# Rescheduling the hand-over from routing to the first expert block: last fold item, first transposes, filler matmuls and two gathers

A Trainium2 kernel in raw Bass, reviewed for correctness before it was run.

## The reference

~~~python
import numpy as np
import jax
import jax.numpy as jnp
def _softmax(x, axis=-1):
    return jax.nn.softmax(x, axis=axis)
def _gelu(x):
    return jax.nn.gelu(x, approximate=True)
def _silu(x):
    return jax.nn.silu(x)
def _sigmoid(x):
    return jax.nn.sigmoid(x)
def _layernorm(x, axis=-1, eps=1e-05):
    m = jnp.mean(x, axis=axis, keepdims=True)
    v = jnp.var(x, axis=axis, keepdims=True)
    return (x - m) / jnp.sqrt(v + eps)
def _scatter_add(tgt, idx, src, axis=0):
    return tgt.at[idx].add(src)
def _segment_sum(src, seg, n):
    return jax.ops.segment_sum(src, seg, n)
kernel_name = 'mk_adaln_ffn_d2_seqx_r8_36c87a'
def setup_inputs(seed: int=0):
    np.random.seed(seed)
    _w = jnp.asarray
    def _rec_inputs():
        import jax
        import jax.numpy as jnp
        _rk = jax.random.key(seed)
        x = -7.109e-05 + 0.9999 * jax.random.normal(jax.random.fold_in(_rk, 1), (128, 32, 256), jnp.float32)
        _lenS = 32 - jax.random.randint(jax.random.fold_in(_rk, 7), (128,), 0, max(1, 32 // 4) + 1, jnp.int32)
        _lenS2 = 32 - jax.random.randint(jax.random.fold_in(_rk, 8), (128,), 0, max(1, 32 // 4) + 1, jnp.int32)
        itok_B_0_7 = jax.random.randint(jax.random.fold_in(_rk, 11), (128,), 0, 8, jnp.int32)
        return (x, itok_B_0_7)
    x, itok_B_0_7 = _rec_inputs()
    def _L0_cond_setup():
        import jax, jax.numpy as jnp
        import numpy as np
        B, C, D, T, N_SUBJECTS = (128, 32, 32, 256, 8)
        key = jax.random.key(seed)
        kx, ks, kw = jax.random.split(key, 3)
        x = jax.random.normal(kx, (B, C, T), dtype=jnp.float32)
        subjects = jax.random.randint(ks, (B,), 0, N_SUBJECTS, dtype=jnp.int64)
        weights = jax.random.normal(kw, (N_SUBJECTS, C, D), dtype=jnp.float32) * (1.0 / C ** 0.5)
        return {'x': x, 'subjects': subjects, 'weights': weights}
    _L0_cond_all = _L0_cond_setup()
    _L0_cond_in = {k: v for k, v in _L0_cond_all.items() if k in ('weights',)}
    del _L0_cond_all
    def _L0_ffn_setup():
        import jax, jax.numpy as jnp
        import numpy as np
        B, T, D, E, H = (4, 256, 256, 4, 1024)
        TOPK = 2
        CAPACITY_FACTOR = 1
        key = jax.random.key(seed)
        k0, k1, k2, k3 = jax.random.split(key, 4)
        x = jax.random.normal(k0, (B, T, D), dtype=jnp.float32)
        Wg = jax.random.normal(k1, (D, E), dtype=jnp.float32) * 0.02
        bg = jnp.zeros((E,), dtype=jnp.float32)
        W1 = jax.random.normal(k2, (E, D, H), dtype=jnp.float32) * (1.0 / np.sqrt(D))
        W2 = jax.random.normal(k3, (E, H, D), dtype=jnp.float32) * (1.0 / np.sqrt(H))
        return {'x': x, 'Wg': Wg, 'bg': bg, 'W1': W1, 'W2': W2}
    _L0_ffn_all = _L0_ffn_setup()
    _L0_ffn_in = {k: v for k, v in _L0_ffn_all.items() if k in ('Wg', 'bg', 'W1', 'W2')}
    del _L0_ffn_all
    def _L1_cond_setup():
        import jax, jax.numpy as jnp
        import numpy as np
        def _lora_linear(x, W, A, B, adapter_indices):
            base = jnp.einsum('bsd,df->bsf', x, W)
            Ai = A[adapter_indices]
            Bi = B[adapter_indices]
            lora = jnp.einsum('bsr,brf->bsf', jnp.einsum('bsd,bdr->bsr', x, Ai), Bi)
            return base + lora
        key = jax.random.key(seed)
        ks = jax.random.split(key, 10)
        H, I, N, R = (256, 1024, 8, 16)
        B, S = (4, 256)
        std_h = 1.0 / np.sqrt(H)
        std_i = 1.0 / np.sqrt(I)
        x = jax.random.normal(ks[0], (B, S, H), dtype=jnp.float32)
        adapter_indices = jax.random.randint(ks[1], (B,), 0, N, dtype=jnp.int32)
        Wg = jax.random.normal(ks[2], (H, I), dtype=jnp.float32) * std_h
        Wu = jax.random.normal(ks[3], (H, I), dtype=jnp.float32) * std_h
        Wd = jax.random.normal(ks[4], (I, H), dtype=jnp.float32) * std_i
        Ag = jax.random.normal(ks[5], (N, H, R), dtype=jnp.float32) * std_h
        Bg = jnp.zeros((N, R, I), dtype=jnp.float32) + 0.01
        Au = jax.random.normal(ks[6], (N, H, R), dtype=jnp.float32) * std_h
        Bu = jnp.zeros((N, R, I), dtype=jnp.float32) + 0.01
        Ad = jax.random.normal(ks[7], (N, I, R), dtype=jnp.float32) * std_i
        Bd = jnp.zeros((N, R, H), dtype=jnp.float32) + 0.01
        return {'x': x, 'Wg': Wg, 'Wu': Wu, 'Wd': Wd, 'Ag': Ag, 'Bg': Bg, 'Au': Au, 'Bu': Bu, 'Ad': Ad, 'Bd': Bd, 'adapter_indices': adapter_indices}
    _L1_cond_all = _L1_cond_setup()
    _L1_cond_in = {k: v for k, v in _L1_cond_all.items() if k in ('Wg', 'Wu', 'Wd', 'Ag', 'Bg', 'Au', 'Bu', 'Ad', 'Bd')}
    del _L1_cond_all
    def _L1_ffn_setup():
        import jax, jax.numpy as jnp
        import numpy as np
        key = jax.random.key(seed)
        k1, k2, k3, k4 = jax.random.split(key, 4)
        B, S, D_IN, D_OUT = (4, 512, 256, 256)
        x = jax.random.normal(k1, (B, S, D_IN), dtype=jnp.float32)
        weight = jax.random.normal(k2, (D_OUT, D_IN), dtype=jnp.float32) * 0.02
        scale_weight = jax.random.uniform(k3, (D_OUT,), dtype=jnp.float32, minval=0.5, maxval=1.5)
        bias = jax.random.normal(k4, (D_OUT,), dtype=jnp.float32) * 0.02
        return {'x': x, 'weight': weight, 'scale_weight': scale_weight, 'bias': bias}
    _L1_ffn_all = _L1_ffn_setup()
    _L1_ffn_in = {k: v for k, v in _L1_ffn_all.items() if k in ('weight', 'scale_weight', 'bias')}
    del _L1_ffn_all
    return {'x': x, 'itok_B_0_7': itok_B_0_7, 'L0_cond_weights': _L0_cond_in['weights'], 'L0_ffn_Wg': _L0_ffn_in['Wg'], 'L0_ffn_bg': _L0_ffn_in['bg'], 'L0_ffn_W1': _L0_ffn_in['W1'], 'L0_ffn_W2': _L0_ffn_in['W2'], 'L1_cond_Wg': _L1_cond_in['Wg'], 'L1_cond_Wu': _L1_cond_in['Wu'], 'L1_cond_Wd': _L1_cond_in['Wd'], 'L1_cond_Ag': _L1_cond_in['Ag'], 'L1_cond_Bg': _L1_cond_in['Bg'], 'L1_cond_Au': _L1_cond_in['Au'], 'L1_cond_Bu': _L1_cond_in['Bu'], 'L1_cond_Ad': _L1_cond_in['Ad'], 'L1_cond_Bd': _L1_cond_in['Bd'], 'L1_ffn_weight': _L1_ffn_in['weight'], 'L1_ffn_scale_weight': _L1_ffn_in['scale_weight'], 'L1_ffn_bias': _L1_ffn_in['bias']}
def reference(x, itok_B_0_7, L0_cond_weights, L0_ffn_Wg, L0_ffn_bg, L0_ffn_W1, L0_ffn_W2, L1_cond_Wg, L1_cond_Wu, L1_cond_Wd, L1_cond_Ag, L1_cond_Bg, L1_cond_Au, L1_cond_Bu, L1_cond_Ad, L1_cond_Bd, L1_ffn_weight, L1_ffn_scale_weight, L1_ffn_bias):
    import jax
    import jax.numpy as jnp
    def _L0_cond_ref(x, subjects, weights):
        import jax, jax.numpy as jnp
        import numpy as np
        B, C, D, T, N_SUBJECTS = (128, 32, 32, 256, 8)
        w = weights[subjects]
        out = jnp.einsum('bct,bcd->bdt', x, w)
        return out
    def _L0_ffn_ref(x, Wg, bg, W1, W2):
        import jax, jax.numpy as jnp
        import numpy as np
        B, T, D, E, H = (4, 256, 256, 4, 1024)
        TOPK = 2
        CAPACITY_FACTOR = 1
        Bq, Tq, Dq = x.shape
        N = Bq * Tq
        capacity = int(N * CAPACITY_FACTOR / E)
        flat_x = x.reshape(N, Dq)
        logits = flat_x @ Wg + bg
        top_vals, top_idx = jax.lax.top_k(logits, TOPK)
        sparse = jnp.full_like(logits, -jnp.inf)
        sparse = sparse.at[jnp.arange(N)[:, None], top_idx].set(top_vals)
        probs = jax.nn.softmax(sparse, axis=-1)
        out = jnp.zeros_like(flat_x)
        for i in range(E):
            assigned = (top_idx == i).any(axis=-1)
            score = jnp.where(assigned, probs[:, i], -jnp.inf)
            sel_p, sel_idx = jax.lax.top_k(score, capacity)
            p = jnp.where(jnp.isfinite(sel_p), sel_p, 0.0)[:, None]
            tok = flat_x[sel_idx]
            h = jax.nn.gelu(tok @ W1[i], approximate=False)
            y = h @ W2[i] * p
            out = out.at[sel_idx].add(y)
        return out.reshape(Bq, Tq, Dq)
    def _L1_cond_ref(x, Wg, Wu, Wd, Ag, Bg, Au, Bu, Ad, Bd, adapter_indices):
        import jax, jax.numpy as jnp
        import numpy as np
        def _lora_linear(x, W, A, B, adapter_indices):
            base = jnp.einsum('bsd,df->bsf', x, W)
            Ai = A[adapter_indices]
            Bi = B[adapter_indices]
            lora = jnp.einsum('bsr,brf->bsf', jnp.einsum('bsd,bdr->bsr', x, Ai), Bi)
            return base + lora
        gate = _lora_linear(x, Wg, Ag, Bg, adapter_indices)
        up = _lora_linear(x, Wu, Au, Bu, adapter_indices)
        h = jax.nn.silu(gate) * up
        return _lora_linear(h, Wd, Ad, Bd, adapter_indices)
    def _L1_ffn_ref(x, weight, scale_weight, bias):
        import jax, jax.numpy as jnp
        import numpy as np
        w = weight * scale_weight[:, None]
        out = jnp.einsum('bsi,oi->bso', x, w) + bias
        return out
    x = x + _L0_ffn_ref(_L0_cond_ref(x, itok_B_0_7, L0_cond_weights), L0_ffn_Wg, L0_ffn_bg, L0_ffn_W1, L0_ffn_W2)
    x = x + _L1_ffn_ref(_L1_cond_ref(x, L1_cond_Wg, L1_cond_Wu, L1_cond_Wd, L1_cond_Ag, L1_cond_Bg, L1_cond_Au, L1_cond_Bu, L1_cond_Ad, L1_cond_Bd, itok_B_0_7), L1_ffn_weight, L1_ffn_scale_weight, L1_ffn_bias)
    return x
_drawn_inputs = setup_inputs
def setup_inputs(seed=0):
    import zlib
    import numpy as np
    out = dict(_drawn_inputs(seed))
    spreads = {'L0_ffn_bg': (0.0, 0.1),
     'L1_cond_Bg': (0.009999999776482582, 0.6),
     'L1_cond_Bu': (0.009999999776482582, 0.6),
     'L1_cond_Bd': (0.009999999776482582, 0.6)}
    factors = {'L1_cond_Ag': 6.321, 'L1_cond_Au': 6.276, 'L1_cond_Ad': 6.232, 'L1_ffn_bias': 3.367}
    for name, (base, spread) in spreads.items():
        noise = np.random.default_rng([zlib.crc32(name.encode()), seed]).standard_normal(out[name].shape)
        drawn = base * np.exp(spread * noise) if base else spread * noise
        out[name] = jnp.asarray(drawn.astype(out[name].dtype))
    for name, factor in factors.items():
        out[name] = (out[name] * factor).astype(out[name].dtype)
    return out
~~~

## The kernel before

This version passed the check below.

Parts that the change does not touch are left out, as marked.

~~~python
import concourse.bass as bass
from concourse import mybir
from contextlib import ExitStack
import numpy as np
P = 128
TOK, D, HID = 4096, 256, 1024
G = TOK // P
E, CAP = 4, 1024
EH = E // 2
Q = CAP // P
R2, Q2 = P // 2, 2 * CAP // P
KD, KH = D // P, HID // P
BT = 512
GB = BT // P
NB0, NB1 = E * CAP // BT, TOK // BT
NAD = 8
C = 2
SB = BT // 32
MAGIC = 12582912.0
LOG2E, LN2_HI, LN2_LO = 1.4426950408889634, 0.693145751953125, 1.4286068203094173e-06
EXP_C = [1 / 5040, 1 / 720, 1 / 120, 1 / 24, 1 / 6, 0.5, 1.0]
SEARCH_STEPS, SEARCH_BITS = 10, 3
HIGH_STEPS, LOW_BITS = 5, 15
CAND = 2 ** SEARCH_BITS - 1
SUMS = 4
RANK = 16
PAIR = 2
ROWB = 2 * HID
ROWP = D + E
DEAD = 65536.0
PLAN_BYTES = 9856
F_COLS = {"ident": P, "adapter": NAD, "gate_w": KD * 32, "subj_w": NAD * 32}
F2_COLS = {"cols": 11, "iota": P, "before": P, "restart": 2 * E * G, "behind": E * G, "gate_b": E,
           "scale": D, "out_bias": KD, "steps": HIGH_STEPS * CAND}
I_COLS = {"subj": G, "sample": TOK // 32}
# ... lines 36 to 52 left out
def adaln_moe_lora(nc, A, outT):
    f32, f32r, bf16 = mybir.dt.float32, mybir.dt.float32r, mybir.dt.bfloat16
    i32, u32, i16 = mybir.dt.int32, mybir.dt.uint32, mybir.dt.int16
    ALU, ACT, AX = mybir.AluOpType, mybir.ActivationFunctionType, mybir.AxisListType
    flat_rows = nc.dram_tensor("flat_rows", (TOK + P, ROWP), f32).ap()
    x1_rows = nc.dram_tensor("x1_rows", (TOK + P, D), f32).ap()
    b_rows = nc.dram_tensor("b_rows", (2 * P, ROWB), f32).ap()
    bd_rows = nc.dram_tensor("bd_rows", (2 * P, D), f32).ap()
    ctx = ExitStack()
    with ctx:
# ... lines 63 to 72 left out
        def sem(name):
            return ctx.enter_context(nc.semaphore(name))
# ... lines 75 to 129 left out
        cursor[0] = work_at
        w1, w2 = two("w1", [P, KD, HID]), two("w2", [P, KH, D])
        w1_raw, w2_raw = sb("w1_raw", [P, KD, HID], f32), sb("w2_raw", [P, KH, D], f32)
        pos_r, pos_q = sb("pos_r", [P, E, G, C], bf16), sb("pos_q", [P, E, G, C], bf16)
# ... lines 134 to 155 left out
        XT_PARTS = [(0, 1024), (1024, 1024), (2048, 1024), (3072, BT), (3584, BT)]
# ... lines 157 to 232 left out
        bank = [ctx.enter_context(nc.psum_tensor(f"bank{i}", [P, BT], f32)) for i in range(8)]
# ... lines 234 to 243 left out
        raw1_in, raw2_in = sem("raw1_in"), sem("raw2_in")
        flat_out = sem("flat_out")
        x1_init, spare_out = sem("x1_init"), sem("spare_out")
        zeroed = sem("zeroed")
        z_mm, z_ev, z_tr, z_in, blocks_in = sem("z_mm"), sem("z_ev"), sem("z_tr"), sem("z_in"), sem("blocks_in")
# ... lines 249 to 276 left out
        out_done = [sem(f"out_done{i}") for i in range(2)]
        b_out, packed_in, placed, ids_mm, ids_in = (sem("b_out"), sem("packed_in"), sem("placed"), sem("ids_mm"),
                                                    sem("ids_in"))
        b_in, bd_in = ([sem(f"{n}{i}") for i in range(2)] for n in ("b_in", "bd_in"))
        a_in = sem("a_in")
        def pieces(t):
            n = max(1, 1024 // t.shape[2])
            return [slice(a, min(a + n, t.shape[1])) for a in range(0, t.shape[1], n)]
        def halves(raw, hi, lo, k, n=BT):
            return [(raw[:, k, i:i + n], hi[:, k, i:i + n], lo[:, k, i:i + n]) for i in range(0, lo.shape[2], n)]
        def rows_of(raw, hi, lo, n):
            return [(raw[:, i:i + n, :], hi[:, i:i + n, :], lo[:, i:i + n, :]) for i in range(0, lo.shape[1], n)]
        SPLITS1 = [*(p for r, w in ((wg_raw, wg), (wu_raw, wu)) for k in range(KD) for p in halves(r, *w, k)),
                   *rows_of(a_raw[:, 0:KD, :], *ag, KD), *rows_of(a_raw[:, KD:2 * KD, :], *au, KD),
                   *halves(b_raw[:, :, 0:HID], *bg, 0), *halves(b_raw[:, :, HID:2 * HID], *bu, 0),
                   *rows_of(raw_wd, *wd, 2), *rows_of(raw_bd, *bd, 1)]
        SPLIT_STEPS = [*range(13, 17), *range(21, 25), 29, 30, 31, *range(32, 38), 42, 43]
        assert len(SPLITS1) == len(SPLIT_STEPS)
        ITEMS = G + KH // 2 + 1
        ROWS_FIRST = 12
        ROW_STEPS = [2] * SEARCH_STEPS
        assert ROWS_FIRST + sum(ROW_STEPS) == G and len(ROW_STEPS) == SEARCH_STEPS
        LAST0 = KH * NB0
        STEPS0 = LAST0 + 2 * KH
        MAKE_STEPS = (6, 8, 10, 12)
        def step0(s):
            b = min(max(s // KH - 1, 0), NB0 - 1)
            part = int(KH <= s < 2 * KH or s >= LAST0 + KH)
            n = BT // 2 if b in (0, NB0 - 1) else BT
            return b, s % KH, part, slice(part * n, (part + 1) * n), slice(0, n)
        PLAN_STEPS = [*range(5 * KH + 2, 6 * KH + 2), *range(7 * KH, 8 * KH)]
        WAIT_ROWS, FOLDS_FIRST = 2, 2
        FIRST_BANKS = (6, 7, 4, 5)
        LO_W1, LO_ALL = 2 * KD, 2 * KD + 2
        def parts_before(b):
            return GB + KD * (b - 1) if b else 0
        out_v = outT.rearrange("k p (s n) -> p k s n", n=32)
        def last_stores(queue, side):
            t, n = NB1 - 1, SB // 4
            mine = [[(2 * j + side) * n + i for i in range(n)] for j in range(2)]
            to = [[queue.value_load(sample_at[0:1, t * SB + i:t * SB + i + 1], min_val=0, max_val=TOK // 32 - 1) for i in half]
                  for half in mine]
            for j in range(2):
                queue.wait_ge(out_ev, KD * (NB1 + j))
                for i, s_ in zip(mine[j], to[j]):
                    queue.dma_start(out_v[:, :, bass.ds(s_, 1), :], out_sb[1][:, :, i * 32:(i + 1) * 32].unsqueeze(2)
                                    ).then_inc(out_done[1], 16)
        block = ctx.enter_context(nc.Block())
        @block.sync
        def _(sp):
            xT_v = A["xT"].rearrange("(k p) n -> p k n", p=P)
            x_v = A["x"].rearrange("(g p) d -> p g d", p=P)
            sp.dma_start(pack_i[:, :], A["pack_i"]).then_inc(pack_in, 16)
            sp.dma_start(pack_f[:, :], A["pack_f"]).then_inc(pack_in, 16)
            for i, (at_, n) in enumerate(XT_PARTS):
                sp.dma_start(xT[i][:, :, :], xT_v[:, :, at_:at_ + n]).then_inc(xT_in[i], 16)
            sp.dma_start(pack_f2[:, :], A["pack_f2"]).then_inc(pack2_in, 16)
            sp.wait_ge(xT_in[2], 16)
            for i in range(8):
                sp.dma_start(x_sb[:, i * GB:(i + 1) * GB, 0:D], x_v[:, i * GB:(i + 1) * GB, :]).then_inc(x_in[i], 16)
            sp.wait_ge(x_in[5], 16)
            def load_w1(e):
                sp.dma_start(w1_raw[:, :, :], A["L0_ffn_W1"][e].rearrange("(k p) n -> p k n", p=P)).then_inc(raw0_in, 16)
            def load_w2(e):
                sp.dma_start(w2_raw[:, :, :], A["L0_ffn_W2"][e].rearrange("(k p) n -> p k n", p=P)).then_inc(raw0_in, 16)
            load_w1(0)
            sp.wait_ge(x_in[7], 16)
# ... lines 344 to 346 left out
            for rows, n in ((x1_rows, D), (flat_rows, ROWP)):
                sp.dma_start(rows[TOK:TOK + P, :], zeros[:, 0:n]).then_inc(spare_out, 16)
            wg_v = A["L1_cond_Wg"].rearrange("(k p) n -> p k n", p=P)
            flat_v = flat_rows[0:TOK].rearrange("(p g) d -> p g d", g=G)
            for i in range(8):
                if i == ROWS_FIRST // GB:
                    sp.wait_ge(flat_out, 16 * i)
                sp.wait_ge(rows_in, i + 1)
                sp.dma_start(flat_v[:, i * GB:(i + 1) * GB, :], x_sb[:, i * GB:(i + 1) * GB, :]).then_inc(flat_out, 16)
                if i == ROWS_FIRST // GB - 1:
                    sp.wait_ge(raw0_in, 16)
# ... lines 358 to 377 left out
            for i in range(1, 4):
                init_x1(i)
            load1((b_raw[:, :, 0:HID], A["bg_all"]), (b_raw[:, :, HID:2 * HID], A["bu_all"]), (a_raw[:, 2 * KD:, :], A["ad_all"]),
                  into=raw2_in)
            for e in range(2, E):
                sp.wait_ge(w1_new, KH * (e - 1))
                sp.wait_ge(w2_new, KH * (e - 1))
                load_w1(e)
                load_w2(e)
            sp.wait_ge(lo1, len(SPLITS1))
            for i, part in enumerate(b_all):
                sp.dma_start(b_rows[i * P:(i + 1) * P, :], part[:, 0, 0:ROWB].bitcast(f32)).then_inc(b_out, 16)
                sp.dma_start(bd_rows[i * P:(i + 1) * P, :], part[:, 0, ROWB:].bitcast(f32)).then_inc(b_out, 16)
            for t in range(NB1 - 1):
                sp.wait_ge(out_ev, KD * (t + 1))
                for i in range(SB):
                    s_ = sp.value_load(sample_at[0:1, t * SB + i:t * SB + i + 1], min_val=0, max_val=TOK // 32 - 1)
                    sp.dma_start(out_v[:, :, bass.ds(s_, 1), :], out_sb[t % 2][:, :, i * 32:(i + 1) * 32].unsqueeze(2)
                                 ).then_inc(out_done[t % 2], 16)
            last_stores(sp, 0)
            sp.wait_ge(out_done[0], 16 * SB * NB1 // 2)
            sp.wait_ge(out_done[1], 16 * SB * NB1 // 2)
        @block.gpsimd
        def _(pool):
            pool.memset(zeros[:, :], 0.0).then_inc(zeroed, 1)
            pool.memset(subj_block[:, :, :], 0.0).then_inc(zeroed, 1)
            pool.memset(mix[:, :, :], 0.0).then_inc(zeroed, 1)
            pool.wait_ge(zeroed, 3)
            pool.wait_ge(mix_rows, 1)
            pool.tensor_copy(mix[96:128, :, 96:128], mix_row[96:128, :, :]).then_inc(mixed, 1)
            def gather(b):
                e, half = b // 2, b % 2
                pool.wait_ge(route_out, e + 1)
                if b:
                    pool.wait_ge(xsT, parts_before(b))
                    pool.wait_ge(slot_in, b)
                for q in range(GB):
                    pool.indirect_dma_start(
                        out=xg[:, q, :], out_offset=None, in_=flat_rows[:, :],
                        in_offset=bass.IndirectOffsetOnAxis(ap=slot_row[:, e, half * GB + q:half * GB + q + 1], axis=0),
                    ).then_inc(gathered[q], 16)
            def scatter(b):
                e, half = b // 2, b % 2
                if b:
                    pool.wait_ge(scattered, 16 * GB * b)
                for q in range(GB):
                    pool.wait_ge(y_out, GB * b + q + 1)
                    pool.indirect_dma_start(
                        out=x1_rows[:, :],
                        out_offset=bass.IndirectOffsetOnAxis(ap=slot_row[:, e, half * GB + q:half * GB + q + 1], axis=0),
                        in_=y_sb[half][:, q, :], in_offset=None, compute_op=ALU.add).then_inc(scattered, 16)
            pool.wait_ge(mixed, 4)
            pool.wait_ge(fold_w_in, 48)
            pool.tensor_tensor(wfT_s[:, :, :], wfT[:, :, :], wf_scale.unsqueeze(1).to_broadcast([P, KD, D]),
                               ALU.mult).then_inc(fold_in, 1)
            pool.wait_ge(flat_out, 128)
            pool.wait_ge(spare_out, 32)
            gather(0)
            for b in range(NB0):
                if b + 1 < NB0:
                    gather(b + 1)
                if b == 2:
                    pool.wait_ge(x1_init, 64)
                    scatter(0)
                if b >= 2:
                    scatter(b - 1)
            def gather_b(t):
                if t >= 2:
                    pool.wait_ge(acc1, t - 1)
                pool.indirect_dma_start(
                    out=b_pair[t % 2][:, :].bitcast(f32), out_offset=None, in_=b_rows[:, :],
                    in_offset=bass.IndirectOffsetOnAxis(ap=b_row[:, t:t + 1], axis=0)).then_inc(b_in[t % 2], 16)
            def gather_bd(t):
                if t >= 2:
                    pool.wait_ge(acc1, t - 1)
                for i in range(2 if t == NB1 - 1 else 1):
                    pool.indirect_dma_start(
                        out=bd_pair[t % 2][:, i, :].bitcast(f32), out_offset=None, in_=bd_rows[:, :],
                        in_offset=bass.IndirectOffsetOnAxis(ap=bd_row[:, i, t:t + 1], axis=0)).then_inc(bd_in[t % 2], 16)
            def gather_x1(t):
                if t >= 2:
                    pool.wait_ge(x1_t, KD * (t - 1))
                for q in range(GB):
                    pool.indirect_dma_start(
                        out=x1_sb[t % 2][:, q, :], out_offset=None, in_=x1_rows[:, :],
                        in_offset=bass.IndirectOffsetOnAxis(ap=x1_row[:, t * GB + q:t * GB + q + 1], axis=0),
                    ).then_inc(x1_in[t % 2], 16)
            pool.wait_ge(b_out, 64)
            pool.wait_ge(packed_in, 1)
            for t in range(2):
                gather_b(t)
            pool.wait_ge(ids_in, 4)
            pool.wait_ge(xsT, parts_before(NB0))
            pool.wait_ge(slot_in, NB0)
            pool.wait_ge(scattered, 16 * GB * (NB0 - 1))
            for q in range(GB):
                pool.indirect_dma_start(
                    out=x1_first[:, q, :], out_offset=None, in_=x1_rows[:, :],
                    in_offset=bass.IndirectOffsetOnAxis(ap=x1_row[:, q:q + 1], axis=0)).then_inc(first_in, 16)
            pool.wait_ge(first_in, 16 * GB)
            scatter(NB0 - 1)
            pool.wait_ge(scattered, 16 * GB * NB0)
            gather_x1(1)
            for t in range(2):
                gather_bd(t)
            for t in range(2, NB1):
                gather_x1(t)
                gather_b(t)
                gather_bd(t)
        @block.scalar
        def _(act):
            act.wait_ge(pack_in, 32)
            act.activation(ident_r[:, :], ident, ACT.Copy).then_inc(ident_in, 1)
            act.wait_ge(zeroed, 2)
            for j in range(4):
                r = slice(32 * j, 32 * j + 32)
                last = act.activation(subj_block[r, :, r], subj_w[r, :, :], ACT.Copy)
            last.then_inc(blocks_in, 1)
            for q in range(4):
                act.wait_ge(z_mm, q + 1)
                act.activation(zT[:, q, :], bank[q][:, 0:2 * P], ACT.Copy).then_inc(z_ev, 1)
            act.wait_ge(mix_rows, 1)
            act.wait_ge(zeroed, 3)
            for j in range(3):
                r = slice(32 * j, 32 * j + 32)
                act.activation(mix[r, :, r], mix_row[r, :, :], ACT.Copy).then_inc(mixed, 1)
            act.wait_ge(pack2_in, 16)
            act.activation(vals[:, :, 0], cols[:, 0:1].to_broadcast([P, G]), ACT.Copy)
            act.activation(vals[:, :, 1], iota[:, 1:G + 1], ACT.Copy).then_inc(vals_in, 1)
            for n in range(ITEMS - 1):
                act.wait_ge(item_mm, n + 1)
                src = bank[n % 4]
                if n < G:
# ... lines 511 to 521 left out
                if n in (ROWS_FIRST + 3, ROWS_FIRST + 5):
                    k = (n - ROWS_FIRST - 3) // 2
                    if k == 0:
                        act.wait_ge(raw0_in, 16)
                    act.activation(w1[0][:, k, :], w1_raw[:, k, :], ACT.Copy).then_inc(hi0, 1)
                if n == G - 1:
                    act.wait_ge(raw0_in, 32)
                    for a in pieces(w2_raw):
                        act.activation(w2[0][:, a, :], w2_raw[:, a, :], ACT.Copy).then_inc(hi0, 1)
                    act.activation(warm[:, :], cols[:, 0:1], ACT.Gelu)
            def first_hi(c):
                act.wait_ge(xsT, c + 1)
                act.activation(xs[0][0][:, :, c * P:(c + 1) * P],
                               bank[FIRST_BANKS[c]][:, 0:KD * P].rearrange("p (k n) -> p k n", k=KD), ACT.Copy).then_inc(xs_hi, 1)
            def slots_hi(b, k, src):
                act.wait_ge(xsT, parts_before(b) + k + 1)
                act.activation(xs[b % 2][0][:, k, :], src[:, :], ACT.Copy).then_inc(xs_hi, 1)
                if k == KD - 1:
                    slot_scales(b)
            def slot_scales(b):
                act.activation(slot_p[:, b // 2, b % 2 * GB:(b % 2 + 1) * GB], xg[:, :, D + b // 2], ACT.Copy).then_inc(slot_in, 1)
            def rows_of_y(b, quarters):
                e = b // 2
                if b >= 2 and quarters[0] == 0:
                    act.wait_ge(scattered, 16 * GB * (b - 1))
                for q in quarters:
                    if b == NB0 - 1 and q >= 2:
                        act.wait_ge(down0, STEPS0 - GB + q + 2)
                    elif q == 0:
                        act.wait_ge(down0, KH * (b + 2))
                    act.activation(y_sb[b % 2][:, q, :], y_at(b, q), ACT.Copy,
                                   scale=slot_p[:, e, (b % 2) * GB + q:(b % 2) * GB + q + 1]).then_inc(y_out, 1)
            def last_hi(q):
                if q >= 2:
                    act.wait_ge(down0, STEPS0 - GB + q + 2)
                elif q == 0:
                    act.wait_ge(down0, KH * (NB0 + 1))
                act.activation(y_last[0][:, q, :], y_at(NB0 - 1, q), ACT.Copy,
                               scale=slot_p[:, E - 1, GB + q:GB + q + 1]).then_inc(y_hi, 1)
            def adapter_column(t, par, i):
                at_ = act.value_load(pair_at[0:1, bass.ds(2 * t + i, 1)], min_val=0, max_val=P - RANK)
                r = slice(i * RANK, (i + 1) * RANK)
                for j in range(2):
                    act.activation(a_pair[par][:, 0:KD, 2 * j:2 * j + 2, r],
                                   a_all[j][:, 0:2 * KD, bass.ds(at_, RANK)].bitcast(f32).rearrange("p (i k) r -> p k i r", i=2),
                                   ACT.Copy)
                return act.activation(ad_pair[par][:, :, r], a_raw[:, 2 * KD:, bass.ds(at_, RANK)], ACT.Copy)
            first_hi(0)
            act.wait_ge(item_mm, ITEMS)
            act.activation(raw_bd[:, 0, :], bank[(ITEMS - 1) % 4][:, 0:D], ACT.Copy).then_inc(item_ev, 1)
            first_hi(1)
            for s in range(STEPS0):
                b, h, part, _, n = step0(s)
                act.wait_ge(up0, s + 1)
                if s >= 4:
                    act.wait_ge(down0, s - 3)
                act.activation(hid[s % 4][0][:, n], bank[s % 2][:, n], ACT.Gelu)
                if s >= 2:
                    act.wait_ge(hid0, s - 1)
                act.activation(hf[s % 2][:, n], bank[s % 2][:, n], ACT.Gelu).then_inc(gelu0, 1)
                if s in (1, 2):
                    first_hi(s + 1)
                if s == 2:
                    slot_scales(0)
                if s in SPLIT_STEPS:
                    i = SPLIT_STEPS.index(s)
                    if i == 0:
                        act.wait_ge(wg_in, 16)
                    if i == 4:
                        act.wait_ge(raw1_in, 48)
                    if i == 10:
                        act.wait_ge(raw2_in, 48)
                    act.activation(SPLITS1[i][1], SPLITS1[i][0], ACT.Copy).then_inc(hi1, 1)
                if h == 1 and part and b:
                    rows_of_y(b, (0, 1))
                    for q in range(2):
                        last_hi(q)
                elif h == 1 and b:
                    rows_of_y(b - 1, range(GB))
                if s == LAST0 + KH + 3:
                    act.wait_ge(packed_in, 1)
                    act.wait_ge(lo1, len(SPLITS1))
                    adapter_column(0, 0, 0)
                if s == LAST0 + KH + 5:
                    adapter_column(0, 0, 1).then_inc(a_in, 1)
                if h in (4, 6) and b + 1 < NB0 and (b or part):
                    slots_hi(b + 1, (4, 6).index(h), bank[6])
                if b % 2 and b < NB0 - 1:
                    if h == 0:
                        act.wait_ge(raw0_in, 32 * (b // 2 + 2))
                    hc = slice(h * P, (h + 1) * P)
                    act.activation(w1[0][:, :, hc], w1_raw[:, :, hc], ACT.Copy).then_inc(nw_hi, 1)
                    if h >= 2:
                        act.wait_ge(down0, s - 1)
                        act.activation(w2[0][:, h - 2, :], w2_raw[:, h - 2, :], ACT.Copy).then_inc(nw_hi, 1)
                if b and b % 2 == 0 and h < 2:
# ... lines 618 to 672 left out
        def _(dve):
# ... lines 674 to 925 left out
            route_read(0)
            def first_lo(c):
                dve.wait_ge(xs_hi, c + 1)
                hi, lo = (t[:, :, c * P:(c + 1) * P] for t in xs[0])
# ... lines 930 to 1015 left out
                    dve.tensor_scalar(x1_row[r, :], bank[2][r, P:2 * P].rearrange("p (j b) -> p j b", b=4)[:, :, b4],
                                      cols[r, 2:3], None, ALU.add).then_inc(ids_in, 1)
                dve.tensor_copy(sample_at[:, :], bank[2][:, 0:P]).then_inc(ids_in, 1)
                dve.tensor_copy(row_at[:, :], bank[2][:, P:P + SB]).then_inc(ids_in, 1)
            def first_tokens():
                dve.wait_ge(ids_in, 6)
                dve.tensor_copy(slot_f[:, :], slot_row[:, E - 1, GB:2 * GB])
                link(dve.scalar_tensor_tensor(first_id[:, :, :], iota[:, 0:32].unsqueeze(1).to_broadcast([P, SB, 32]), float(G),
                                              over(row_at[:, :], 32), ALU.mult, ALU.add))
            def picked(q):
                dve.tensor_scalar(pick[:, q, :], first_id[:, :, :].rearrange("p s n -> p (s n)"), slot_f[:, q:q + 1], None,
                                  ALU.is_equal).then_inc(pick_in, 1)
            def last_lo(q):
                dve.wait_ge(y_hi, q + 1)
                dve.scalar_tensor_tensor(y_last[1][:, q, :], y_at(NB0 - 1, q), slot_p[:, E - 1, GB + q:GB + q + 1],
                                         y_last[0][:, q, :].bitcast(f32), ALU.mult, ALU.subtract).then_inc(y_lo, 1)
            behind_all(later, 2)
            dve.wait_ge(ranked, 2)
            prefixes(later)
            for k in range(KD):
                dve.wait_ge(hi0, k + 1)
                for at_ in range(0, HID, HID // 2):
                    dve.tensor_tensor(w1[1][:, k, at_:at_ + HID // 2], w1_raw[:, k, at_:at_ + HID // 2],
                                      w1[0][:, k, at_:at_ + HID // 2].bitcast(f32), ALU.subtract).then_inc(lo0, 1)
            first_w2_lo(0)
            for c in range(2):
                first_lo(c)
            first_w2_lo(1)
            for s in range(STEPS0):
                b, h, part, _, n = step0(s)
                hi, lo = hid[s % 4]
                dve.wait_ge(gelu0, s + 1)
                dve.tensor_tensor(lo[:, n], hf[s % 2][:, n], hi[:, n].bitcast(f32), ALU.subtract).then_inc(hid0, 1)
                if s in (1, 2):
                    first_lo(s + 1)
                if h in (4, 6) and b + 1 < NB0 and (b or part):
                    slots_lo(b + 1, (4, 6).index(h), bank[6])
                if s == 3:
                    quarters(later)
                if s == 4:
                    positions(later)
                if s in MAKE_STEPS:
                    route_make(1, MAKE_STEPS.index(s))
                if 0 < b < E - 1 and 1 <= h < 5:
                    if h == 1:
                        dve.wait_ge(route_mm, b + 1)
                    route_make(b + 1, h - 1)
                if b < E - 1 and h == 7 and (b or part):
                    route_read(b + 1)
                if s in SPLIT_STEPS:
                    i = SPLIT_STEPS.index(s)
                    dve.wait_ge(hi1, i + 1)
                    dve.tensor_tensor(SPLITS1[i][2], SPLITS1[i][0], SPLITS1[i][1].bitcast(f32), ALU.subtract).then_inc(lo1, 1)
                if b % 2 and b < NB0 - 1:
                    hc = slice(h * P, (h + 1) * P)
                    new_lo(w1[1][:, :, hc], w1[0][:, :, hc], w1_raw[:, :, hc], w1_new)
                    if h >= 2:
                        new_lo(w2[1][:, h - 2, :], w2[0][:, h - 2, :], w2_raw[:, h - 2, :], w2_new)
                if b and b % 2 == 0 and h < 2:
                    new_lo(w2[1][:, KH - 2 + h, :], w2[0][:, KH - 2 + h, :], w2_raw[:, KH - 2 + h, :], w2_new)
                if b == 4 and h < 2:
                    count_adapters() if h == 0 else rank_samples()
                if s in PLAN_STEPS:
                    i = PLAN_STEPS.index(s)
                    choose_pair(i // 2) if i % 2 == 0 else fill_tile(i // 2)
                if s == LAST0:
                    pair_rows()
                if s == LAST0 + 2:
# ... lines 1084 to 1209 left out
        def _(pe):
            def product(out, lhs, rhs, start, stop):
# ... lines 1212 to 1214 left out
                return pe.matmul(out, ll, rh, start=False, stop=stop, skip_group_check=True)
            def at(parts, *index):
                return tuple(p[index] for p in parts)
            every = slice(None)
            pe.wait_ge(pack_in, 32)
# ... lines 1220 to 1245 left out
            pe.wait_ge(mixed, 4)
            def item(n):
                if G <= n < ITEMS - 1:
                    for a in range(2):
                        fold_half(n, a)
# ... lines 1251 to 1273 left out
            for n in range(ROWS_FIRST):
                item(n)
            for i in range(SEARCH_STEPS):
                for hf_, into in enumerate((bank[7], bank[5])):
# ... lines 1278 to 1283 left out
                for n in range(ROWS_FIRST + sum(ROW_STEPS[:i]), ROWS_FIRST + sum(ROW_STEPS[:i + 1])):
                    item(n)
            for i, es in enumerate((slice(0, 1), slice(1, E))):
                pe.wait_ge(ranks_in, i + 1)
# ... lines 1288 to 1291 left out
            for n in range(G, G + FOLDS_FIRST):
                item(n)
            def keep_busy(n, into, parts):
                for _ in range(n):
                    pe.matmul(into[:, :], parts[0][:, 0, 0:P], parts[0][:, 0, 0:BT], start=True, stop=True)
            def route(e):
                if e:
                    pe.wait_ge(route_out, e)
                for g in range(G):
                    if g % (G // 4) == 0:
                        pe.wait_ge(route_in, 4 * e + g // (G // 4) + 1)
                    for j in range(2):
                        last = pe.matmul(bank[7][j * R2:(j + 1) * R2, 0:Q * C], onehot_r[:, g, :],
                                         slotted[:, g, j * Q:(j + 1) * Q, :].rearrange("p q c -> p (q c)"),
                                         start=g == 0, stop=g == G - 1, tile_position=(0, j * R2))
                last.then_inc(route_mm, 1)
            def slots_transposed(b, k, into):
                pe.wait_ge(xs_lo, parts_before(b) + k)
                for c in range(GB):
                    pe.wait_ge(gathered[c], 16 * (b + 1))
                    last = pe.transpose(into[:, c * P:(c + 1) * P].bitcast(f32r), xg[:, c, k * P:(k + 1) * P].bitcast(f32r), ident_r[:, :])
                last.then_inc(xsT, 1)
            route(0)
            for n in range(G + FOLDS_FIRST, ITEMS - 1):
                item(n)
            pe.wait_ge(ident_in, 1)
            pe.wait_ge(hi0, KD)
            def first_transposed(c):
                pe.wait_ge(gathered[c], 16)
                for k in range(KD):
                    last = pe.transpose(bank[FIRST_BANKS[c]][:, k * P:(k + 1) * P].bitcast(f32r),
                                        xg[:, c, k * P:(k + 1) * P].bitcast(f32r), ident_r[:, :])
                last.then_inc(xsT, 1)
            first_transposed(0)
            item(ITEMS - 1)
            first_transposed(1)
            pe.wait_ge(item_ev, ITEMS)
            keep_busy(WAIT_ROWS, bank[2], w1)
            pe.wait_ge(lo0, LO_W1)
            def first_up(out, c):
                (w_hi, w_lo), (x_hi, x_lo) = w1, xs[0]
                for k in range(KD):
                    for i, w in enumerate((w_hi, w_lo)):
                        pe.matmul(out, w[:, k, 0:P], x_hi[:, k, c], start=k == 0 and i == 0, stop=False, skip_group_check=True)
                pe.wait_ge(xs_lo, 2)
                for k in range(KD):
                    last = pe.matmul(out, w_hi[:, k, 0:P], x_lo[:, k, c], start=False, stop=k == KD - 1, skip_group_check=True)
                return last
            def down(s, split=False):
                b, h, part, _, n = step0(s)
                if s == 0:
                    pe.wait_ge(lo0, LO_ALL)
                pe.wait_ge(hid0, s + 1)
                if h == 0 and b >= 2 and not part:
                    pe.wait_ge(y_out, GB * (b - 1))
                if b % 2 == 0 and b:
                    pe.wait_ge(w2_new, KH * (b // 2 - 1) + h + 1)
                for i in range(n.stop // P):
                    q = 2 * part + i
                    last = product(y_at(b, q), at(hid[s % 4], every, slice(i * P, (i + 1) * P)), at(w2, every, h, every),
                                   start=h == 0 and (q % 2 == 0 or b == NB0 - 1), stop=h == KH - 1)
                    if split:
                        last.then_inc(down0, 1)
                if not split:
                    last.then_inc(down0, 1)
            for s in range(STEPS0):
                b, h, part, c, n = step0(s)
                if s >= 2:
                    pe.wait_ge(gelu0, s - 1)
                if h == 0 and not part and b:
                    pe.wait_ge(xs_lo, parts_before(b + 1))
                if b % 2 == 0 and b:
                    pe.wait_ge(w1_new, KH * (b // 2 - 1) + h + 1)
                if s in (0, KH):
                    pe.wait_ge(xs_hi, 2 * part + 2)
                if s == KH:
                    pe.wait_ge(xs_lo, 2 * part + 2)
                if s == 0:
                    last = first_up(bank[s % 2][:, n], c)
                else:
                    for k in range(KD):
                        last = product(bank[s % 2][:, n], at(w1, every, k, slice(h * P, (h + 1) * P)),
                                       at(xs[b % 2], every, k, c), start=k == 0, stop=k == KD - 1)
                last.then_inc(up0, 1)
                if s >= 2:
                    down(s - 2)
                if s in (1, 2):
                    first_transposed(s + 1)
                if h in (3, 5) and b + 1 < NB0 and (b or part):
                    slots_transposed(b + 1, (3, 5).index(h), bank[6])
                if h == 6 and b < E - 1 and (b or part):
                    route(b + 1)
                if s == LAST0 + KH - 1:
                    pe.wait_ge(placed, 1)
                    pe.wait_ge(y_out, GB * (NB0 - 1))
                    pe.matmul(bank[2][:, 0:P], sample_id[:, 0, :], goes_is[:, :], start=True, stop=True)
                    for i in range(2):
                        last = pe.matmul(bank[2][:, P:2 * P], sample_id[:, 1 + i, :], goes_is[:, :], start=i == 0, stop=i == 1)
                    last.then_inc(ids_mm, 1)
            down(STEPS0 - 2)
            pe.wait_ge(ids_in, 6)
            pe.wait_ge(first_in, 16 * GB)
            for k in range(KD):
                for c in range(GB):
                    last = pe.transpose(bank[2 + k][:, c * P:(c + 1) * P].bitcast(f32r),
                                        x1_first[:, c, k * P:(k + 1) * P].bitcast(f32r), ident_r[:, :])
                last.then_inc(x1_t, 1)
            down(STEPS0 - 1, split=True)
            def x1_transposed(par, loads, prior, k, into):
                pe.wait_ge(x1_in[par], loads)
                pe.wait_ge(*prior)
                for c in range(GB):
                    last = pe.transpose(into[:, c * P:(c + 1) * P].bitcast(f32r), x1_sb[par][:, c, k * P:(k + 1) * P].bitcast(f32r), ident_r[:, :])
                last.then_inc(x1_t, 1)
            def low_rank_down(t, par, steps):
                pe.wait_ge(prod1, KH * t + steps[-1] + 1)
                for h in steps:
                    r = slice(32 * (h % 4), 32 * (h % 4) + 32)
                    last = pe.matmul(bank[6][r, :], ad_pair[par][:, h, :], prod[par][h][:, :], start=h < 4, stop=h >= 4,
                                     skip_group_check=True, tile_position=(0, 32 * (h % 4)))
                if steps[-1] == KH - 1:
# ... lines 1413 to 1526 left out
            for k in range(KD):
                from_last(k)
            def first_hi(k, h, sides=(0, 1)):
                hc = slice(h * P, (h + 1) * P)
                for i in sides:
# ... lines 1532 to 1534 left out
                    pe.matmul(out, w_lo[:, k, hc], x1s[0][0][:, k, :], start=False, stop=False, skip_group_check=True)
            def first_lo(h):
                hc = slice(h * P, (h + 1) * P)
                for i, (w_hi, _) in enumerate((wg, wu)):
# ... lines 1539 to 1543 left out
            for h in range(2):
                first_hi(0, h)
            pe.wait_ge(x1_act, KD)
            first_hi(1, 0, (0,))
            pe.wait_ge(x1_lo, KD)
            pe.wait_ge(a_in, 1)
            low_rank(0)
            first_hi(1, 0, (1,))
            first_lo(0)
            first_hi(1, 1)
            first_lo(1)
            for h in range(2):
                pair_half(0, 0, 0, ug[0], bank[h], h, gate1, 0)
# ... lines 1557 to 1571 left out
def kernel(**inputs):
# ... lines 1573 to 1581 left out
    small = {
        **consts,
        "gate_w": gate_w.reshape(P, KD * 32),
        "subj_w": np.tile(a["L0_cond_weights"].transpose(1, 0, 2).reshape(32, NAD * 32), (4, 1)),
# ... lines 1586 to 1607 left out
    args = {n[3:]: nc.dram_tensor(n, v.shape, _mybir.dt.from_np(v.dtype), kind="ExternalInput").ap()
            for n, v in arrays.items()}
    outT = nc.dram_tensor("outT", (KD, P, TOK), _mybir.dt.float32, kind="ExternalOutput").ap()
# ... lines 1611 to 1615 left out
~~~

## The change

The change tightens the start of the expert FFN. The last fold item is issued while the first gather is in flight, and the warm-up matmuls fill the gap between the first two token transposes. The remaining two transposes of block 0 move to steps 1 and 3 so that they interleave better with the first up and down products. On the gather queue, the second adapter-row gather goes behind the x1 gathers, which are needed sooner.

~~~diff
--- before.py
+++ after.py
@@ -306,8 +306,9 @@
             return b, s % KH, part, slice(part * n, (part + 1) * n), slice(0, n)
         PLAN_STEPS = [*range(5 * KH + 2, 6 * KH + 2), *range(7 * KH, 8 * KH)]
         WAIT_ROWS, FOLDS_FIRST = 2, 2
         FIRST_BANKS = (6, 7, 4, 5)
+        LATE_STEPS = (1, 3)
         LO_W1, LO_ALL = 2 * KD, 2 * KD + 2
         def parts_before(b):
             return GB + KD * (b - 1) if b else 0
         out_v = outT.rearrange("k p (s n) -> p k s n", n=32)
@@ -407,8 +408,11 @@
             pool.tensor_copy(mix[96:128, :, 96:128], mix_row[96:128, :, :]).then_inc(mixed, 1)
             def gather(b):
                 e, half = b // 2, b % 2
                 pool.wait_ge(route_out, e + 1)
+                if b == 0:
+                    pool.wait_ge(flat_out, 128)
+                    pool.wait_ge(spare_out, 32)
                 if b:
                     pool.wait_ge(xsT, parts_before(b))
                     pool.wait_ge(slot_in, b)
                 for q in range(GB):
@@ -429,10 +433,8 @@
             pool.wait_ge(mixed, 4)
             pool.wait_ge(fold_w_in, 48)
             pool.tensor_tensor(wfT_s[:, :, :], wfT[:, :, :], wf_scale.unsqueeze(1).to_broadcast([P, KD, D]),
                                ALU.mult).then_inc(fold_in, 1)
-            pool.wait_ge(flat_out, 128)
-            pool.wait_ge(spare_out, 32)
             gather(0)
             for b in range(NB0):
                 if b + 1 < NB0:
                     gather(b + 1)
@@ -463,18 +465,18 @@
                         in_offset=bass.IndirectOffsetOnAxis(ap=x1_row[:, t * GB + q:t * GB + q + 1], axis=0),
                     ).then_inc(x1_in[t % 2], 16)
             pool.wait_ge(b_out, 64)
             pool.wait_ge(packed_in, 1)
-            for t in range(2):
-                gather_b(t)
+            gather_b(0)
             pool.wait_ge(ids_in, 4)
             pool.wait_ge(xsT, parts_before(NB0))
             pool.wait_ge(slot_in, NB0)
             pool.wait_ge(scattered, 16 * GB * (NB0 - 1))
             for q in range(GB):
                 pool.indirect_dma_start(
                     out=x1_first[:, q, :], out_offset=None, in_=x1_rows[:, :],
                     in_offset=bass.IndirectOffsetOnAxis(ap=x1_row[:, q:q + 1], axis=0)).then_inc(first_in, 16)
+            gather_b(1)
             pool.wait_ge(first_in, 16 * GB)
             scatter(NB0 - 1)
             pool.wait_ge(scattered, 16 * GB * NB0)
             gather_x1(1)
@@ -565,11 +567,11 @@
                     act.activation(a_pair[par][:, 0:KD, 2 * j:2 * j + 2, r],
                                    a_all[j][:, 0:2 * KD, bass.ds(at_, RANK)].bitcast(f32).rearrange("p (i k) r -> p k i r", i=2),
                                    ACT.Copy)
                 return act.activation(ad_pair[par][:, :, r], a_raw[:, 2 * KD:, bass.ds(at_, RANK)], ACT.Copy)
-            first_hi(0)
             act.wait_ge(item_mm, ITEMS)
             act.activation(raw_bd[:, 0, :], bank[(ITEMS - 1) % 4][:, 0:D], ACT.Copy).then_inc(item_ev, 1)
+            first_hi(0)
             first_hi(1)
             for s in range(STEPS0):
                 b, h, part, _, n = step0(s)
                 act.wait_ge(up0, s + 1)
@@ -578,11 +580,11 @@
                 act.activation(hid[s % 4][0][:, n], bank[s % 2][:, n], ACT.Gelu)
                 if s >= 2:
                     act.wait_ge(hid0, s - 1)
                 act.activation(hf[s % 2][:, n], bank[s % 2][:, n], ACT.Gelu).then_inc(gelu0, 1)
-                if s in (1, 2):
-                    first_hi(s + 1)
-                if s == 2:
+                if s in LATE_STEPS:
+                    first_hi(2 + LATE_STEPS.index(s))
+                if s == LATE_STEPS[1]:
                     slot_scales(0)
                 if s in SPLIT_STEPS:
                     i = SPLIT_STEPS.index(s)
                     if i == 0:
@@ -1045,10 +1047,10 @@
                 b, h, part, _, n = step0(s)
                 hi, lo = hid[s % 4]
                 dve.wait_ge(gelu0, s + 1)
                 dve.tensor_tensor(lo[:, n], hf[s % 2][:, n], hi[:, n].bitcast(f32), ALU.subtract).then_inc(hid0, 1)
-                if s in (1, 2):
-                    first_lo(s + 1)
+                if s in LATE_STEPS:
+                    first_lo(2 + LATE_STEPS.index(s))
                 if h in (4, 6) and b + 1 < NB0 and (b or part):
                     slots_lo(b + 1, (4, 6).index(h), bank[6])
                 if s == 3:
                     quarters(later)
@@ -1321,13 +1323,13 @@
                 for k in range(KD):
                     last = pe.transpose(bank[FIRST_BANKS[c]][:, k * P:(k + 1) * P].bitcast(f32r),
                                         xg[:, c, k * P:(k + 1) * P].bitcast(f32r), ident_r[:, :])
                 last.then_inc(xsT, 1)
+            item(ITEMS - 1)
             first_transposed(0)
-            item(ITEMS - 1)
+            keep_busy(WAIT_ROWS, bank[2], w1)
             first_transposed(1)
             pe.wait_ge(item_ev, ITEMS)
-            keep_busy(WAIT_ROWS, bank[2], w1)
             pe.wait_ge(lo0, LO_W1)
             def first_up(out, c):
                 (w_hi, w_lo), (x_hi, x_lo) = w1, xs[0]
                 for k in range(KD):
@@ -1374,10 +1376,10 @@
                                        at(xs[b % 2], every, k, c), start=k == 0, stop=k == KD - 1)
                 last.then_inc(up0, 1)
                 if s >= 2:
                     down(s - 2)
-                if s in (1, 2):
-                    first_transposed(s + 1)
+                if s in LATE_STEPS:
+                    first_transposed(2 + LATE_STEPS.index(s))
                 if h in (3, 5) and b + 1 < NB0 and (b or part):
                     slots_transposed(b + 1, (3, 5).index(h), bank[6])
                 if h == 6 and b < E - 1 and (b or part):
                     route(b + 1)
~~~

## The check

The check is the build for the chip, then a run in the instruction-level simulator with its race detector on. The run must end, and the outputs must be finite and agree with the reference within bounds. The ways it can end:

A. it passes
B. a data race: two accesses to the same memory (SBUF, PSUM or DRAM) that nothing orders, a PSUM bank conflict among them
C. a semaphore race: a wait that different increments can meet, or an increment or clear that is not ordered with a wait and can change what the wait sees
D. deadlock or hang: instructions wait on each other for ever, whether the build finds the cycle, the simulator stops, or the run times out
E. NaN or inf turns up in an output or on the way
F. wrong values: finite, but they differ from the reference by more than the check allows
G. a read of memory that was never written or still holds another tile's data, or an access out of bounds
H. the build refuses the kernel: no space, an operand or instruction that the hardware rules do not allow, or a check of the builder such as low-precision accumulation
I. the chip stops the program with an error

## The review, before the run

**Constants.** `ITEMS = G + KH // 2 + 1` is 37, so the last item is 36. Items rotate over `bank[n % 4]`: item 33 uses bank 1, item 34 bank 2, item 35 bank 3 and item 36 bank 0. ACT drains them in order, and `item_ev` counts the drains.

**Least trusted place: `keep_busy(WAIT_ROWS, bank[2], w1)`.** It used to follow `pe.wait_ge(item_ev, ITEMS)`, so every item, including item 34 in bank 2, had been drained before the filler overwrote that bank. It now runs before that wait. What PE has observed by then is as follows:
- `hi0 >= KD` is met by the copies in ACT's loop at n = 15 and 17, far before item 34.
- `item(36)` reuses bank 0, last held by item 32. The body of `item` is left out, but four-bank rotation needs only `item_ev >= 33`. That does not cover item 34, which needs 35.
- `first_transposed(0)` waits for `gathered[0] >= 16`. Behind it stand `route_out >= 1`, `flat_out >= 128` and `spare_out >= 32`. `route_out` comes from DVE's `route_read(0)` after `route(0)`, and PE issues items 34 and 35 only after `route(0)`. `flat_out` follows `rows_in`, which concerns rows below G = 32. Neither visibly passes through ACT's drain of item 34.
- `first_hi(0)` now sits after the `raw_bd` copy on ACT, but PE waits for no `xs_hi` before the filler.

So the filler's PE write of bank 2 and ACT's read of item 34 from bank 2 appear unordered. In practice the gather probably takes long enough for ACT to finish, so values would likely survive. A happens-before detector still reports the pair. On the chip, the Trainium skill's PSUM page says that different engines on one bank and quadrant at once raise a collision error. The one escape is a hidden, stronger wait inside `item`.

**Checked and found safe.**
- Banks 0 and 1 for the up products: `pe.wait_ge(item_ev, ITEMS)` still precedes `first_up`.
- Bank 7 in `first_transposed(1)`: `gathered[1]` follows `route_out`, so `route_read(0)` has finished with the bank.
- `w1[0]` as filler operand: `pe.wait_ge(hi0, KD)` still comes first.
- `LATE_STEPS = (1, 3)`: PE at s = 3 needs `gelu0 >= 2` and, in `down(1)`, `hid0 >= 2`. Both come from steps 0 and 1 of ACT and DVE. ACT at s = 3 then needs `xsT >= 4`, and DVE needs `xs_hi >= 4`. There is no cycle.
- First consumers of parts 2 and 3: at `s == KH` PE waits for `xs_hi` and `xs_lo` at 4, five steps after the move.
- Bank 5 at step 3: block 0's down products appear to use the 2/3 bank pair, and ACT and DVE are chained through `xsT` and `xs_hi`.
- `slot_scales(0)` follows `first_hi(3)`, so all four gathers of `xg` have landed. `gather(1)` waits for `xsT >= 4` and `slot_in >= 1` before overwriting `xg`.
- `first_hi(0)` after `raw_bd`: PE issues `item(36)` before `first_transposed(0)`, so ACT's order matches and nothing deadlocks.
- `gather(0)`: the same three waits in another order, with Pool waiting on nothing new.
- `gather_b(1)`: it still follows `b_out` and `packed_in`. The added waits depend only on block work, not on `b_in[1]`, and the total increment is unchanged.
- Shapes, dtypes and arithmetic are unchanged, so a numeric fault is unlikely.

**Chances.** A 30%, B 61%, C 2%, D 3%, E 0.5%, F 1.5%, G 1%, H 0.5%, I 0.5%.

Forecast: B

## The result

The version failed with a data race.

~~~text
PsumBankConflict: PSUM bank conflict (core 0): PE WRITE(bank2) and the earlier Activation READ(bank2) both use PSUM bank 2, partitions 0-31, and nothing orders them: the earlier instruction is Activation instruction #62 and engine PE is only synchronized with Activation instructions through #60. Two engines may not access one 2048-byte PSUM bank within the same 32-partition quadrant at the same time, reads included and whether or not their bytes overlap (here partitions 0-127 on Activation and 0-127 on PE): the bank is one single-ported RAM per partition and the hardware does not arbitrate. On trn2 the NEFF runs to completion and NRT reports TRAINIUM_NC_ERROR_TYPE_PSUM_COLLISION (NRT_EXEC_COMPLETED_WITH_ERR, code 1004), a colliding read can return corrupted data and a colliding Activation or DVE write is mostly dropped; measured for every pairing of a PE write, an Activation read or write and a DVE read or write in one block, clean across quadrants and across banks. Order the two with a semaphore wait, or put them on different banks. (neuron-cc's scheduler fences such pairs, in a pass concourse does not run; Tile serializes the accesses to each PSUM bank.)
Prior Instruction I-2584 : ACT Activation wait:S[item_mm]>=35 out=[dt.float32@raw_wd_123_set+1024:[[2048, 128], [1, 512]]] in=[dt.float32@bank2_set:[[512, 128], [1, 512]], 0, 1, 0] func=ActivationFunctionType.Copy  update:S[item_ev]++1
Current Instruction I-6174 :  PE Matmult out=[dt.float32@bank2_set:[[512, 128], [1, 512]]] in=[dt.float32r@w1_hi_92_set:[[2048, 128], [1, 512]], dt.float32r@w1_hi_92_set:[[2048, 128], [1, 128]]] start_tensor_calc=True stop_tensor_calc=True tile_size=(128, 128) tile_position=(0, 0) 
~~~

## The repair

A later version passed the same check. Against the failing version:

~~~diff
--- before.py
+++ after.py
@@ -1320,18 +1320,19 @@
             pe.wait_ge(hi0, KD)
             def first_transposed(c):
                 pe.wait_ge(gathered[c], 16)
                 for k in range(KD):
                     last = pe.transpose(bank[FIRST_BANKS[c]][:, k * P:(k + 1) * P].bitcast(f32r),
                                         xg[:, c, k * P:(k + 1) * P].bitcast(f32r), ident_r[:, :])
                 last.then_inc(xsT, 1)
             item(ITEMS - 1)
             first_transposed(0)
+            pe.wait_ge(item_ev, ITEMS - 1)
             keep_busy(WAIT_ROWS, bank[2], w1)
             first_transposed(1)
             pe.wait_ge(item_ev, ITEMS)
             pe.wait_ge(lo0, LO_W1)
             def first_up(out, c):
                 (w_hi, w_lo), (x_hi, x_lo) = w1, xs[0]
                 for k in range(KD):
                     for i, w in enumerate((w_hi, w_lo)):
                         pe.matmul(out, w[:, k, 0:P], x_hi[:, k, c], start=k == 0 and i == 0, stop=False, skip_group_check=True)
~~~

## Why

**The fault.** `keep_busy(WAIT_ROWS, bank[2], w1)` was moved above `pe.wait_ge(item_ev, ITEMS)`. That wait had been the only visible line ordering the filler's writes to bank 2 after ScalarE's last read of that bank as an item buffer.

**The count.** `ITEMS = G + KH // 2 + 1` is 32 + 4 + 1 = 37. ScalarE drains item `n` from `bank[n % 4]` after `act.wait_ge(item_mm, n + 1)`. The instruction in the report waits for `S[item_mm]>=35`, so it is the drain of n = 34, and 34 % 4 = 2 gives bank 2. It copies 512 columns into `raw_wd` and adds one to `item_ev`.

At one increment per item, PE must see `item_ev` at 35 before it may write bank 2. The report says PE was synchronized with Activation "through #60", while this read is #62.

That gap fits PE's last knowledge being the drain of item 32, which `item(36)` would need before reusing bank 0. The body of `item` is left out, so the match is inferred.

**Why the waits in between do not help.**
- `pe.wait_ge(hi0, KD)` is met by copies in ScalarE's loop at n = 15 and 17.
- `first_transposed(0)` waits for `gathered[0]`. That gather stands behind `route_out`, `flat_out` and `spare_out`. PE issues `route(0)` before items 34 and 35, so `route(0)` finishing does not imply that item 34 was drained, and no printed line on the way to `route_out` adds that.
- The report confirms that no other path carried the order.

In the old order, `item_ev` at 37 covered every drain. The conflict covers the same 512 columns on all 128 partitions, so it is not merely two neighbours in one bank.

**The repair.** It adds `pe.wait_ge(item_ev, ITEMS - 1)` before `keep_busy`. Reaching 36 means that items 0 to 35 have been drained, item 34 among them.

This is a cure: the filler now waits for the read's own increment. It adds no cycle, because PE has issued items 0 to 35 before the wait and ScalarE's drain loop for them comes before its first `first_hi`. Item 36 need not be drained yet, so the filler can still run without waiting for that drain. The later `pe.wait_ge(item_ev, ITEMS)` still protects bank 0 before `first_up`.

By the count, 35 would be enough for bank 2 (not run).

**What is unrelated.** The repair leaves these as they were, and that version passed:
- `LATE_STEPS`;
- the waits moved into `gather`;
- the later `gather_b(1)`;
- `first_hi(0)` behind the `raw_bd` copy;
- `item(ITEMS - 1)` ahead of `first_transposed(0)`.

**Not settled.** The evidence does not show whether the two accesses overlap in time in any run, or whether values would have been wrong. The failing run stopped at the ordering report.

## On a chip

Yes, if the timing lets the two meet: the Trainium skill's PSUM page says that two engines in one bank and quadrant at once raise a collision error with status 1004 and mostly give the reader wrong data. By the code, a filler that merely ran first would also leave its own product in the columns that ScalarE copies into `raw_wd`. How often either would happen is not shown.

## The review in hindsight

The review was right in letter, place and pair of instructions. The deciding step was to take the wait that the filler used to follow and ask what each remaining wait proves: "That does not cover item 34, which needs 35." It counted the bank rotation, named item 34 in bank 2, and traced `hi0` and `gathered` back to their sources. The report agrees on both engines, the bank and the item.

One remark had little under it: "In practice the gather probably takes long enough for ACT to finish, so values would likely survive." Nothing shown gives those times. The forecast did not depend on it, since the review went on to say that an ordering check reports the pair anyway.

The 30% left for a pass rested on the hidden body of `item`, which the review named as the one possible escape.

## What to carry to other kernels

When filler or warm-up work is moved earlier, list every wait it used to follow and find which one released its scratch bank. For a rotating set of banks, compute the last user of that bank and the semaphore value its drain produces, then check that a wait before the new place reaches it. A long wait on something else, such as a gather, gives no order unless its chain proves that drain complete. Where only some of the drains matter, a wait on a lower count of the same semaphore can keep some of the new overlap; check that its increments come in a fixed order, as they do here from one engine's drains, or the lower count does not say which drains are done.
